# Gate stage of the ViT block: fp16 one-hot count matmuls fused over experts, vector-engine constant setup reordered, and the wait for the second-layer weights relocated

A Trainium2 kernel in raw Bass, reviewed for correctness before it was run.

## The reference

~~~python
import numpy as np
import jax
import jax.numpy as jnp
def _softmax(x, axis=-1):
    return jax.nn.softmax(x, axis=axis)
def _gelu(x):
    return jax.nn.gelu(x, approximate=True)
def _silu(x):
    return jax.nn.silu(x)
def _sigmoid(x):
    return jax.nn.sigmoid(x)
def _layernorm(x, axis=-1, eps=1e-05):
    m = jnp.mean(x, axis=axis, keepdims=True)
    v = jnp.var(x, axis=axis, keepdims=True)
    return (x - m) / jnp.sqrt(v + eps)
def _scatter_add(tgt, idx, src, axis=0):
    return tgt.at[idx].add(src)
def _segment_sum(src, seg, n):
    return jax.ops.segment_sum(src, seg, n)
kernel_name = 'mk_vit_tower_cls_d1_tok_img768_r4_be69f2'
def setup_inputs(seed: int=0):
    np.random.seed(seed)
    _w = jnp.asarray
    def _rec_inputs():
        import jax
        import jax.numpy as jnp
        _rk = jax.random.key(seed)
        x = -0.00016672 + 0.999947 * jax.random.normal(jax.random.fold_in(_rk, 1), (128, 3, 224, 224), jnp.float32)
        cls_tok = 0.02 * jax.random.normal(jax.random.fold_in(_rk, 5), (1, 1, 192), jnp.float32)
        return (x, cls_tok)
    x, cls_tok = _rec_inputs()
    def _L0_tok_setup():
        import jax, jax.numpy as jnp
        import numpy as np
        B, C, H, W = (64, 3, 96, 96)
        PS = 16
        PATCH_DIM = C * PS * PS
        EMBED_DIM = 192
        def patchify(x):
            b, c, h, w = x.shape
            n_p = h // PS
            p = x.reshape(b, c, n_p, PS, n_p, PS)
            p = p.transpose(0, 1, 2, 4, 3, 5)
            p = p.reshape(b, c, n_p * n_p, PS * PS)
            p = p.transpose(0, 2, 1, 3)
            return p.reshape(b, n_p * n_p, c * PS * PS)
        key = jax.random.key(seed)
        k1, k2, k3 = jax.random.split(key, 3)
        x = jax.random.normal(k1, (B, C, H, W), dtype=jnp.float32)
        scale = 1.0 / np.sqrt(PATCH_DIM)
        W_proj = jax.random.uniform(k2, (EMBED_DIM, PATCH_DIM), dtype=jnp.float32, minval=-scale, maxval=scale)
        b_proj = jax.random.uniform(k3, (EMBED_DIM,), dtype=jnp.float32, minval=-scale, maxval=scale)
        return {'x': x, 'W_proj': W_proj, 'b_proj': b_proj}
    _L0_tok_all = _L0_tok_setup()
    _L0_tok_in = {k: v for k, v in _L0_tok_all.items() if k in ('W_proj', 'b_proj')}
    del _L0_tok_all
    def _L0_attn_setup():
        import jax, jax.numpy as jnp
        import numpy as np
        SEQ_LEN = 1024
        EMB = 3
        FILTER_ORDER = 16
        CH = 192
        BATCH = 16
        SHIFT = 0.0
        MODULATE = True
        USE_BIAS = True
        FAST_DECAY_PCT = 0.3
        SLOW_DECAY_PCT = 1.5
        TARGET = 0.01
        def _pos_emb(L):
            t = jnp.linspace(0.0, 1.0, L)
            bands = (EMB - 1) // 2
            t_rescaled = jnp.linspace(0.0, float(L - 1), L)
            w = 2.0 * jnp.pi * t_rescaled / L
            f = jnp.linspace(0.0001, float(max(bands - 1, 0)), bands)
            z_c = jnp.exp(-1j * f[None, :] * w[:, None])
            z = jnp.concatenate([t[:, None], jnp.real(z_c), jnp.imag(z_c)], axis=-1)
            return (z.astype(jnp.float32), t.astype(jnp.float32))
        def _implicit_filter(L, w1, b1, w2, b2, w3, b3, freq, deltas_abs):
            z, t = _pos_emb(L)
            h = jnp.sin(freq * (z @ w1.T + b1))
            h = jnp.sin(freq * (h @ w2.T + b2))
            h = h @ w3.T + b3
            if MODULATE:
                decay = jnp.exp(-t[:, None] * deltas_abs[None, :])
                h = h * (decay + SHIFT)
            return h
        def fft_conv(u, k):
            seqlen = u.shape[-2]
            fft_size = 2 * seqlen
            u_f = jnp.fft.rfft(u.astype(jnp.float32), n=fft_size, axis=-2)
            k_f = jnp.fft.rfft(k.astype(jnp.float32), n=fft_size, axis=-2) / fft_size
            y = jnp.fft.irfft(u_f * k_f, n=fft_size, axis=-2)[..., :seqlen, :]
            return y.astype(u.dtype)
        key = jax.random.key(seed)
        ks = jax.random.split(key, 8)
        u = jax.random.normal(ks[0], (BATCH, SEQ_LEN, CH), dtype=jnp.float32)
        w1 = jax.random.normal(ks[1], (FILTER_ORDER, EMB), dtype=jnp.float32) * 0.5
        b1 = jax.random.normal(ks[2], (FILTER_ORDER,), dtype=jnp.float32) * 0.1
        w2 = jax.random.normal(ks[3], (FILTER_ORDER, FILTER_ORDER), dtype=jnp.float32) * 0.25
        b2 = jax.random.normal(ks[4], (FILTER_ORDER,), dtype=jnp.float32) * 0.1
        w3 = jax.random.normal(ks[5], (CH, FILTER_ORDER), dtype=jnp.float32) * 0.25
        b3 = jax.random.normal(ks[6], (CH,), dtype=jnp.float32) * 0.1
        freq = jnp.ones((FILTER_ORDER,), dtype=jnp.float32)
        max_decay = np.log(TARGET) / FAST_DECAY_PCT
        min_decay = np.log(TARGET) / SLOW_DECAY_PCT
        deltas_abs = jnp.abs(jnp.linspace(min_decay, max_decay, CH)).astype(jnp.float32)
        bias = jax.random.normal(ks[7], (CH,), dtype=jnp.float32)
        return {'u': u, 'w1': w1, 'b1': b1, 'w2': w2, 'b2': b2, 'w3': w3, 'b3': b3, 'freq': freq, 'deltas_abs': deltas_abs, 'bias': bias}
    _L0_attn_all = _L0_attn_setup()
    _L0_attn_in = {k: v for k, v in _L0_attn_all.items() if k in ('w1', 'b1', 'w2', 'b2', 'w3', 'b3', 'freq', 'deltas_abs', 'bias')}
    del _L0_attn_all
    def _L0_ffn_setup():
        import jax, jax.numpy as jnp
        import numpy as np
        B, T, E = (2, 256, 192)
        H = 768
        N_EXP = 4
        key = jax.random.key(seed)
        ks = jax.random.split(key, 8)
        s_e = 1.0 / np.sqrt(E)
        s_h = 1.0 / np.sqrt(H)
        return {'x': jax.random.normal(ks[0], (B, T, E), dtype=jnp.float32), 'Wg': jax.random.uniform(ks[1], (E, N_EXP), minval=-s_e, maxval=s_e, dtype=jnp.float32), 'bg': jax.random.uniform(ks[2], (N_EXP,), minval=-s_e, maxval=s_e, dtype=jnp.float32), 'W1': jax.random.uniform(ks[3], (N_EXP, E, H), minval=-s_e, maxval=s_e, dtype=jnp.float32), 'b1': jax.random.uniform(ks[4], (N_EXP, H), minval=-s_e, maxval=s_e, dtype=jnp.float32), 'W2': jax.random.uniform(ks[5], (N_EXP, H, E), minval=-s_h, maxval=s_h, dtype=jnp.float32), 'b2': jax.random.uniform(ks[6], (N_EXP, E), minval=-s_h, maxval=s_h, dtype=jnp.float32)}
    _L0_ffn_all = _L0_ffn_setup()
    _L0_ffn_in = {k: v for k, v in _L0_ffn_all.items() if k in ('Wg', 'bg', 'W1', 'b1', 'W2', 'b2')}
    del _L0_ffn_all
    return {'x': x, 'cls_tok': cls_tok, 'L0_tok_W_proj': _L0_tok_in['W_proj'], 'L0_tok_b_proj': _L0_tok_in['b_proj'], 'L0_attn_w1': _L0_attn_in['w1'], 'L0_attn_b1': _L0_attn_in['b1'], 'L0_attn_w2': _L0_attn_in['w2'], 'L0_attn_b2': _L0_attn_in['b2'], 'L0_attn_w3': _L0_attn_in['w3'], 'L0_attn_b3': _L0_attn_in['b3'], 'L0_attn_freq': _L0_attn_in['freq'], 'L0_attn_deltas_abs': _L0_attn_in['deltas_abs'], 'L0_attn_bias': _L0_attn_in['bias'], 'L0_ffn_Wg': _L0_ffn_in['Wg'], 'L0_ffn_bg': _L0_ffn_in['bg'], 'L0_ffn_W1': _L0_ffn_in['W1'], 'L0_ffn_b1': _L0_ffn_in['b1'], 'L0_ffn_W2': _L0_ffn_in['W2'], 'L0_ffn_b2': _L0_ffn_in['b2']}
def reference(x, cls_tok, L0_tok_W_proj, L0_tok_b_proj, L0_attn_w1, L0_attn_b1, L0_attn_w2, L0_attn_b2, L0_attn_w3, L0_attn_b3, L0_attn_freq, L0_attn_deltas_abs, L0_attn_bias, L0_ffn_Wg, L0_ffn_bg, L0_ffn_W1, L0_ffn_b1, L0_ffn_W2, L0_ffn_b2):
    import jax
    import jax.numpy as jnp
    def _L0_tok_ref(x, W_proj, b_proj):
        import jax, jax.numpy as jnp
        import numpy as np
        B, C, H, W = (64, 3, 96, 96)
        PS = 16
        PATCH_DIM = C * PS * PS
        EMBED_DIM = 192
        def patchify(x):
            b, c, h, w = x.shape
            n_p = h // PS
            p = x.reshape(b, c, n_p, PS, n_p, PS)
            p = p.transpose(0, 1, 2, 4, 3, 5)
            p = p.reshape(b, c, n_p * n_p, PS * PS)
            p = p.transpose(0, 2, 1, 3)
            return p.reshape(b, n_p * n_p, c * PS * PS)
        patches = patchify(x)
        return jnp.einsum('bnd,ed->bne', patches, W_proj) + b_proj
    def _L0_attn_ref(u, w1, b1, w2, b2, w3, b3, freq, deltas_abs, bias):
        import jax, jax.numpy as jnp
        import numpy as np
        SEQ_LEN = 1024
        EMB = 3
        FILTER_ORDER = 16
        CH = 192
        BATCH = 16
        SHIFT = 0.0
        MODULATE = True
        USE_BIAS = True
        FAST_DECAY_PCT = 0.3
        SLOW_DECAY_PCT = 1.5
        TARGET = 0.01
        def _pos_emb(L):
            t = jnp.linspace(0.0, 1.0, L)
            bands = (EMB - 1) // 2
            t_rescaled = jnp.linspace(0.0, float(L - 1), L)
            w = 2.0 * jnp.pi * t_rescaled / L
            f = jnp.linspace(0.0001, float(max(bands - 1, 0)), bands)
            z_c = jnp.exp(-1j * f[None, :] * w[:, None])
            z = jnp.concatenate([t[:, None], jnp.real(z_c), jnp.imag(z_c)], axis=-1)
            return (z.astype(jnp.float32), t.astype(jnp.float32))
        def _implicit_filter(L, w1, b1, w2, b2, w3, b3, freq, deltas_abs):
            z, t = _pos_emb(L)
            h = jnp.sin(freq * (z @ w1.T + b1))
            h = jnp.sin(freq * (h @ w2.T + b2))
            h = h @ w3.T + b3
            if MODULATE:
                decay = jnp.exp(-t[:, None] * deltas_abs[None, :])
                h = h * (decay + SHIFT)
            return h
        def fft_conv(u, k):
            seqlen = u.shape[-2]
            fft_size = 2 * seqlen
            u_f = jnp.fft.rfft(u.astype(jnp.float32), n=fft_size, axis=-2)
            k_f = jnp.fft.rfft(k.astype(jnp.float32), n=fft_size, axis=-2) / fft_size
            y = jnp.fft.irfft(u_f * k_f, n=fft_size, axis=-2)[..., :seqlen, :]
            return y.astype(u.dtype)
        L = u.shape[-2]
        k = _implicit_filter(L, w1, b1, w2, b2, w3, b3, freq, deltas_abs)
        y = fft_conv(u, k)
        if USE_BIAS:
            y = y + u * bias
        return y
    def _L0_ffn_ref(x, Wg, bg, W1, b1, W2, b2):
        import jax, jax.numpy as jnp
        import numpy as np
        B, T, E = (2, 256, 192)
        H = 768
        N_EXP = 4
        gate_logits = jnp.einsum('bte,en->btn', x, Wg) + bg
        top = jnp.argmax(gate_logits, axis=-1)
        h = jax.nn.gelu(jnp.einsum('bte,neh->nbth', x, W1) + b1[:, None, None, :], approximate=False)
        y = jnp.einsum('nbth,nhe->nbte', h, W2) + b2[:, None, None, :]
        onehot = jax.nn.one_hot(top, N_EXP, dtype=x.dtype)
        out = jnp.einsum('nbte,btn->bte', y, onehot)
        return out
    h = _L0_tok_ref(x, L0_tok_W_proj, L0_tok_b_proj)
    h = jnp.concatenate([jnp.broadcast_to(cls_tok, (h.shape[0], 1, h.shape[2])), h], axis=1)
    h = h + _L0_attn_ref(_layernorm(h, axis=-1), L0_attn_w1, L0_attn_b1, L0_attn_w2, L0_attn_b2, L0_attn_w3, L0_attn_b3, L0_attn_freq, L0_attn_deltas_abs, L0_attn_bias)
    h = h + _L0_ffn_ref(_layernorm(h, axis=-1), L0_ffn_Wg, L0_ffn_bg, L0_ffn_W1, L0_ffn_b1, L0_ffn_W2, L0_ffn_b2)
    return h
_drawn_inputs = setup_inputs
def setup_inputs(seed=0):
    import zlib
    import numpy as np
    out = dict(_drawn_inputs(seed))
    spreads = {'L0_attn_freq': (1.0, 0.6)}
    factors = {'L0_attn_w1': 18.589,
     'L0_attn_b1': 26.782,
     'L0_attn_w2': 47.408,
     'L0_attn_b2': 65.865,
     'L0_attn_w3': 16.861,
     'L0_attn_b3': 53.464,
     'L0_attn_deltas_abs': 200.0,
     'L0_ffn_b1': 4.427,
     'L0_ffn_b2': 3.041}
    for name, (base, spread) in spreads.items():
        noise = np.random.default_rng([zlib.crc32(name.encode()), seed]).standard_normal(out[name].shape)
        drawn = base * np.exp(spread * noise) if base else spread * noise
        out[name] = jnp.asarray(drawn.astype(out[name].dtype))
    for name, factor in factors.items():
        out[name] = (out[name] * factor).astype(out[name].dtype)
    return out
~~~

## The kernel before

This version passed the check below.

Parts that the change does not touch are left out, as marked.

~~~python
from contextlib import ExitStack
import math
import concourse.bass as bass
from concourse import mybir
P = 128
F32 = mybir.dt.float32
F16 = mybir.dt.float16
I32 = mybir.dt.int32
ALU = mybir.AluOpType
ACT = mybir.ActivationFunctionType
AX_X = mybir.AxisListType.X
B, IC, IMG = 128, 3, 224
PS = 16
G = IMG // PS
L = 1 + G * G
D = 192
E = 4
HID = 768
FO = 16
EPS = 1e-5
KC = IC * PS * PS // P
ROWS = 8
CHUNK = ROWS * IMG
HALF = G // 2
HT = HALF * P
CG = 4
NCG = D // CG
L1 = L - P
PADDED = P - 1 + L
SKEW_SLOTS = 4
ROW = 196
STAT0, STAT1, TOKEN = 192, 193, 194
TS = 256
NB = HID // P
WAVES = (82, 115)
TG = 4
PB = 2 * D // P
BY_ACT = (3, 2)
AHEAD = 5
WSCALE = 64.0
LOW = 64
NOWHERE = 1 << 20
MAGIC = 1.5 * 2.0 ** 23
WAVE_TILES = tuple((n * P + E * (TS - 1)) // TS for n in WAVES)
NT = sum(WAVE_TILES)
W1F = E * HID
W2F = E * NB * D
WF = 2 * W1F + W2F
SEND, SEND_FIRST = 3, 8
assert SEND_FIRST + SEND * WAVE_TILES[0] >= 2 * WAVE_TILES[1]
assert sum(WAVES) == L and WAVE_TILES[0] % 4 == 0 and TG % 2 == 0
def vit_block(nc, x, cls_tok, wprojT, b_proj, zT, trow, fw1T, fw2T, fw3T, fcols, f3cols,
              w_gate, b_gate, w1, b1c, w2, b2, ident_d, triu_d, tokno_d, padno_d, tileno_d, out):
    kpad = nc.dram_tensor("kpad", (D, PADDED), F32).ap()
    wsplit = nc.dram_tensor("wsplit", (P, 2 * WF), F16).ap()
    rows = nc.dram_tensor("rows", (NT * TS, ROW), F32).ap()
    out_rows = out.rearrange("b t c -> (b t) c")
    x_chunks = x.rearrange("b c (r y) w -> b c r (y w)", y=ROWS)
    with ExitStack() as whole:
        def sem(name):
            return whole.enter_context(nc.semaphore(name))
        def sb(stack, name, shape, dt=F32):
            return stack.enter_context(nc.sbuf_tensor(name, shape, dt))
        H = sb(whole, "H", [P, L, ROW])
# ... lines 65 to 68 left out
        stage_b(nc, sem, sb, H, ident, kpad)
        stage_c(nc, sem, sb, H, Hflat, ident, w_gate, b_gate, b1c, b2, triu_d, tokno_d, padno_d, tileno_d,
                wsplit, rows, out_rows)
def stage_a(nc, sem, sb, H, Hflat, ident, x_chunks, cls_tok, wprojT, b_proj, zT, trow, fw1T, fw2T, fw3T,
            fcols, f3cols, w1, w2, ident_d, kpad, wsplit):
    with ExitStack() as st:
        xr = sb(st, "xr", [P, KC, CHUNK])
        xh = sb(st, "xh", [P, 2, HT], F16)
        xl = sb(st, "xl", [P, 2, HT], F16)
        wp = sb(st, "wp", [P, 2, KC, D], F16)
        bp = sb(st, "bp", [P, D])
        bn = sb(st, "bn", [P, HALF, 6])
        tp = [st.enter_context(nc.psum_tensor(f"tp{i}", [P, 1024], F32)) for i in range(2)]
        acc = st.enter_context(nc.psum_tensor("acc", [P, 8, 256], F32))
# ... lines 83 to 107 left out
 sem(s) for s in ("turned", "high", "low", "half_acc", "bn_done", "stats_done"))
# ... lines 109 to 116 left out
        def _(sp):
            sp.dma_start(ident[:, :], ident_d).then_inc(consts_in, 16)
            for dst, src in ((z_s, zT), (t_s, trow.partition_broadcast(96)), (fw1_s, fw1T), (fw2_s, fw2T),
                             (fw3_s, fw3T), (fc, fcols), (f3[:, 0:6], f3cols)):
                sp.dma_start(dst, src).then_inc(consts_in, 16)
            sp.dma_start(bp[:, :], b_proj.partition_broadcast(P)).then_inc(consts_in, 16)
            sp.dma_start(wp_raw, wprojT.rearrange("(k p) e -> p k e", p=P)).then_inc(consts_in, 16)
            for k in range(KC):
# ... lines 125 to 134 left out
        def _(act):
            act.dma_start(H[:, 0, 0:D], cls_tok.partition_broadcast(P)).then_inc(cls_in, 16)
            act.dma_start(w_raw[:, 0:W1F].rearrange("p (e h) -> p e h", e=E),
                          w1[:, 0:P, :].rearrange("e c h -> c e h")).then_inc(wraw_in, 16)
# ... lines 139 to 143 left out
            act.wait_ge(consts_in, 16 * 10)
            act.activation(wp[:, 0, :, :], wp_raw, ACT.Copy, scale=WSCALE).then_inc(wsp_hi, 1)
            for n in range(2):
                act.wait_ge(f_dve, 7 * n + 7)
# ... lines 148 to 151 left out
            act.wait_ge(wraw_in, 64)
            act.activation(w_hl[:, 0, :], w_raw, ACT.Copy, scale=WSCALE).then_inc(wsp_hi, 1)
            act.wait_ge(wsp_lo, 2)
            act.dma_start(wsplit, w_hl.rearrange("p h f -> p (h f)")).then_inc(wsplit_out, 16)
# ... lines 156 to 178 left out
        def _(pe):
            pe.wait_ge(consts_in, 16 * 10)
            pe.matmul(tp[0][0:FO, 0:L], fw1_s, z_s, start=True, stop=True).then_inc(f_mm, 1)
            pe.wait_ge(f_act, 1)
            pe.matmul(tp[1][0:FO, 0:L], fw2_s, hid, start=True, stop=True).then_inc(f_mm, 1)
            pe.wait_ge(f_act, 2)
            for h in range(2):
                pe.matmul(tp[0][0:96, 512 * h:512 * h + L], fw3_s[:, 96 * h:96 * h + 96], hid,
                          start=True, stop=True).then_inc(f_mm, 1)
            pe.wait_ge(f_dve, 18)
            pe.wait_ge(wsp_lo, 1)
            def turn(n, q):
# ... lines 191 to 194 left out
                for i in range(HALF):
                    piece = xp[n % 2][i // 4]
                    mm = pe.transpose(tp[n % 2][:, i * P:(i + 1) * P], piece[:, i % 4 * P:i % 4 * P + P], ident[:, :])
                mm.then_inc(turned, 1)
            def project(n, q, hn):
                k, s = n % KC, n % 2
                pe.wait_ge(high, q + 1)
                pe.wait_ge(low, q + 1)
                for i in range(HALF):
# ... lines 204 to 212 left out
                    if i in (3, HALF - 1):
                        mm.then_inc(half_acc, 1)
            turn(0, 0)
            with pe.Fori(0, G - 1) as gy:
# ... lines 217 to 230 left out
        def _(dve):
# ... lines 232 to 238 left out
            dve.scalar_tensor_tensor(wp[:, 1, :, :], wp_raw, WSCALE, wp[:, 0, :, :], ALU.mult,
                                     ALU.subtract).then_inc(wsp_lo, 1)
            for n in range(2):
                dve.wait_ge(f_mm, n + 1)
# ... lines 243 to 263 left out
            dve.scalar_tensor_tensor(w_hl[:, 1, :], w_raw, WSCALE, w_hl[:, 0, :], ALU.mult,
                                     ALU.subtract).then_inc(wsp_lo, 1)
            def pairs(v):
                return v.rearrange("p t (h s) -> p t h s", h=2)[:, :, :, 1:3]
# ... lines 268 to 272 left out
            def low_part(n, q):
                dve.wait_ge(high, q + 1)
                dve.tensor_tensor(xl[:, n % 2, :], tp[n % 2][:, 0:HT], xh[:, n % 2, :], ALU.subtract).then_inc(low, 1)
            def tokens_out(hn, t0):
                for i0, i1, c in ((0, 4, 1), (4, HALF, 2)):
# ... lines 278 to 291 left out
            SHARE = (0, 2, 3, 5, 6, 7)
# ... lines 293 to 332 left out
def stage_b(nc, sem, sb, H, ident, kpad):
    with ExitStack() as st:
# ... lines 335 to 343 left out
        tp0 = st.enter_context(nc.psum_tensor("tp0b", [P, 2, 512], F32))
        tp1 = st.enter_context(nc.psum_tensor("tp1b", [L1, 2, 512], F32))
        yps = st.enter_context(nc.psum_tensor("yps", [P, 2, CG, 256], F32))
# ... lines 347 to 405 left out
        def _(pool):
            pool.wait_ge(ln1, 2)
            def centre(g, s):
                wait(pool, normed, g - 1)
                pool.tensor_tensor(dif[:, s, :, :], Hc[:, bass.ds(CG * g, CG), :],
                                   m1[:, :].rearrange("p (o t) -> p o t", o=1).to_broadcast([P, CG, L]),
                                   ALU.subtract).then_inc(centred, 1)
            centre(0, 0)
            centre(1, 1)
# ... lines 415 to 432 left out
        def _(pe):
            def turn(g, s):
                pe.wait_ge(normed, g + 1)
                wait(pe, evac0, 2 * (g - 1))
                for c in range(CG):
                    pe.transpose(tp0[:, s, c * P:(c + 1) * P], u[:, s, c, L1:L], ident[:, :])
                    mm = pe.transpose(tp1[:, s, c * P:(c + 1) * P], u[:, s, c, 0:L1], ident[:, :])
                mm.then_inc(turned, 1)
            def convolve(g, s, slot, uses):
                pe.wait_ge(evac0, 2 * g + 2)
                pe.wait_ge(skew_in[slot], 16 * uses)
                wait(pe, added, g - 1)
                for c in range(CG):
# ... lines 446 to 449 left out
                    mm = pe.matmul(o[:, P:L], uT1[:, s, t], skew[0:L1, slot, c, P - L1:P], start=False, stop=True,
                                   skip_group_check=True)
                mm.then_inc(conv, 1)
            turn(0, 0)
            turn(1, 1)
# ... lines 455 to 467 left out
GROUPS = tuple((n + TG - 1) // TG for n in WAVES)
# ... lines 469 to 488 left out
def waits(eng, constant, *counts):
    counts = [(sem, value if isinstance(value, int) else eng.to_reg(value)) for sem, value in counts]
    eng.wait_ge(*constant)
    for sem, value in counts:
        wait(eng, sem, value)
def wait(eng, sem, value):
    if isinstance(value, int) and value <= 0:
        return
    eng.wait_ge(sem, value)
def stage_c(nc, sem, sb, H, Hflat, ident, w_gate, b_gate, b1c, b2, triu_d, tokno_d, padno_d, tileno_d,
            wsplit, rows, out_rows):
    with ExitStack() as st:
        w1s = sb(st, "w1s", [P, 2, 2 * W1F], F16)
        b1s = sb(st, "b1s", [P, E * NB])
        b2s = sb(st, "b2s", [P, E, D])
        dest = [sb(st, f"dest{w}", [P, n], I32) for w, n in enumerate(WAVES)]
        paddest = [sb(st, f"paddest{w}", [P, 8], I32) for w in range(2)]
        padrow = sb(st, "padrow", [P, ROW])
        experts = sb(st, "experts", [1, NT], I32)
        gate_stack = ExitStack()
        gs = gate_stack
        NW = max(P, *WAVES)
        wg_raw = sb(gs, "wg_raw", [P, PB, 2 * E])
        wg = sb(gs, "wg", [P, PB, 2, 2 * E], F16)
        bg = sb(gs, "bg", [P, E])
        triu = sb(gs, "triu", [P, P])
        ones = sb(gs, "ones", [P, NW])
        padno = sb(gs, "padno", [P, 8])
        padpos = sb(gs, "padpos", [P, 8])
        padt = sb(gs, "padt", [P, 8])
        tileno = sb(gs, "tileno", [1, NT])
        tilee = sb(gs, "tilee", [1, NT])
        tilet = sb(gs, "tilet", [1, NT])
        tokno = sb(gs, "tokno", [P, L], I32)
        bn = sb(gs, "bn2", [P, L, 6])
        v2 = sb(gs, "v2", [P, NW])
        t2 = sb(gs, "t2", [P, NW])
        xn4 = sb(gs, "xn4", [P, 2, TG, D])
        hTh = sb(gs, "hTh", [P, 2, TG // 2 * PB * P], F16)
        hTl = sb(gs, "hTl", [P, 2, TG // 2 * PB * P], F16)
        lg = (xn4[:, :, :, :].rearrange("p s i c -> p (s i c)")[:, 0:(NW + NW % 2) * E]
              .rearrange("p (t e) -> p t e", e=E))
        oh = sb(gs, "oh", [P, E, NW])
        pos = sb(gs, "pos", [P, E, NW])
        mx = sb(gs, "mx", [P, NW])
        cnt = sb(gs, "cnt", [P, 8 * E])
        gate_stack.close()
        w2s = sb(st, "w2s", [P, 2, W2F], F16)
        at = [0]
        def take(shape, dt=F32, parts=P):
            n = math.prod(shape) * (1 if dt != F16 else 2) // (1 if dt != F16 else 4)
            v = Hflat[0:parts, at[0]:at[0] + n]
            at[0] += n
            assert at[0] <= WAVES[0] * ROW
            if dt != F32:
                v = v.bitcast(dt)
# ... lines 545 to 547 left out
        xn = take([2, 2, D])
        xT = take([2, 2 * TS], F16)
        xTl = take([2, TS], F16)
        gel = take([NB, TS])
        gh = take([2, NB, TS], F16)
        gl = take([2, NB, TS], F16)
        z = take([2, 2, ROW])
        zi = [take([2]).bitcast(I32) for s in range(2)]
        ps = st.enter_context(nc.psum_tensor("cps", [P, 8, 512], F32))
        cc, w1_in, w2_in, sorted0, sorted1 = (sem(s) for s in ("c_consts", "w1_in", "w2_in", "sorted0", "sorted1"))
# ... lines 558 to 569 left out
        def turned_tokens(s):
            return ps[:, 2 * s:2 * s + 2, :].rearrange("p a b -> p (a b)")[:, 0:TG // 2 * PB * P]
        def token_row(g, i, w):
            t = TG * (g - sum(GROUPS[:w])) + sum(WAVES[:w]) + i
            return H[:, bass.ds(t, 1), :].rearrange("p o c -> p (o c)")
        def expert_of(eng, i):
            return eng.value_load(experts[0:1, bass.ds(i, 1)]).with_bounds(min_val=0, max_val=E - 1)
        def x_rows(i):
            return rows[bass.ds(TS * i, TS), :].rearrange("(p j) c -> p (j c)", j=2)
        def send(pool, w, n0, n1):
            for n in range(n0, n1):
                t = n - WAVES[w]
                source, place = ((H[:, sum(WAVES[:w]) + n, :], dest[w][:, n:n + 1]) if t < 0 else
                                 (padrow[:, :], paddest[w][:, t:t + 1]))
                pool.indirect_dma_start(out=rows, out_offset=bass.IndirectOffsetOnAxis(ap=place, axis=0),
                                        in_=source, in_offset=None, bounds_check=NT * TS - 1,
                                        oob_is_err=False).then_inc((sorted0, sorted1)[w], 16)
        @block.sync
        def _(sp):
            for dst, src in ((wg_raw[:, :, :], w_gate),
                             (bg[:, :], b_gate.partition_broadcast(P)), (triu[:, :], triu_d),
                             (padno[:, :], padno_d), (tileno[:, :], tileno_d), (tokno[:, :], tokno_d),
                             (b1s[:, :], b1c),
                             (b2s[:, :, :].rearrange("p e c -> p (e c)"),
                              b2.rearrange("e c -> (e c)").partition_broadcast(P))):
                sp.dma_start(dst, src).then_inc(cc, 16)
            for h in range(2):
                sp.dma_start(w1s[:, h, :], wsplit[:, h * WF:h * WF + 2 * W1F]).then_inc(w1_in, 16)
            def load(i, s):
                wait(sp, xn_ready, i - 3)
                wait(sp, z_done, i - 3)
                sp.dma_start(xt[:, s, :, :].rearrange("p j c -> p (j c)"), x_rows(i)).then_inc(x_in[s], 16)
            n0 = WAVE_TILES[0]
            sp.wait_ge(sorted0, 16 * 2 * WAVE_TILES[0])
            for i in range(4):
                if i == 3:
                    sp.wait_ge(ready[1], 1)
                    for h in range(2):
                        sp.dma_start(w2s[:, h, :], wsplit[:, h * WF + 2 * W1F:(h + 1) * WF]).then_inc(w2_in, 16)
                load(i, i)
            with sp.Fori(1, n0 // 4) as it:
                for s in range(4):
                    load(4 * it + s, s)
            sp.wait_ge(sorted1, 16 * 2 * WAVE_TILES[1])
            with sp.Fori(n0 // 4, NT // 4) as it:
                for s in range(4):
                    load(4 * it + s, s)
            for i in range(NT // 4 * 4, NT):
                load(i, i % 4)
        @block.vector
        def _(dve):
            n = [0]
            def step(ins):
                ins.then_inc(g_step, 1)
                n[0] += 1
                dve.wait_ge(g_step, n[0])
            def stats(t):
                dve.bn_stats(bn[:, bass.ds(t, 1), :].rearrange("p o s -> p (o s)"),
                             H[:, bass.ds(t, 1), 0:D].rearrange("p o c -> p (o c)")).then_inc(g_bn, 1)
            with dve.Fori(0, WAVES[0] // 9) as it:
                for i in range(9):
                    stats(9 * it + i)
            for t in range(WAVES[0] // 9 * 9, WAVES[0]):
                stats(t)
            dve.wait_ge(cc, 16 * 8)
            step(dve.memset(padrow[:, :], 0.0))
            step(dve.tensor_scalar(padrow[:, TOKEN:TOKEN + 1].bitcast(I32), padrow[:, 0:1], float(NOWHERE), None, ALU.add))
            step(dve.memset(ones[:, :], 1.0))
            step(dve.tensor_copy(H[:, :, TOKEN].bitcast(I32), tokno[:, :]))
            dve.wait_ge(wg_high, 1)
            dve.scalar_tensor_tensor(wg[:, :, 1, :], wg_raw[:, :, :], WSCALE, wg[:, :, 0, :], ALU.mult,
                                     ALU.subtract).then_inc(wg_low, 1)
            t0, tile0 = 0, 0
            for w, nw in enumerate(WAVES):
                nt = WAVE_TILES[w]
                dve.wait_ge(g_bn, t0 + nw)
                mean, var = H[:, t0:t0 + nw, STAT0], H[:, t0:t0 + nw, STAT1]
                v, t_, r = v2[:, 0:nw], t2[:, 0:nw], mx[:, 0:nw]
                m_even, s_even, m_odd, s_odd = (bn[:, t0:t0 + nw, c] for c in (1, 2, 4, 5))
                step(dve.tensor_tensor(t_, m_even, m_odd, ALU.subtract))
                step(dve.scalar_tensor_tensor(t_, t_, 0.25 * D, t_, ALU.mult, ALU.mult))
                step(dve.tensor_tensor(v, s_even, s_odd, ALU.add))
                step(dve.tensor_tensor(v, v, t_, ALU.add))
                step(dve.tensor_tensor(mean, m_even, m_odd, ALU.add))
                step(dve.tensor_scalar(mean, mean, 0.5, None, ALU.mult))
                dve.tensor_scalar(v, v, 1.0 / D, EPS, ALU.mult, ALU.add).then_inc(stats_ready, 1)
                dve.wait_ge(g_sqrt, w + 1)
                step(dve.reciprocal(r, t_))
                step(dve.tensor_tensor(t_, r, r, ALU.mult))
                step(dve.tensor_tensor(t_, t_, v, ALU.mult))
                step(dve.tensor_scalar(t_, t_, -0.5, 1.5, ALU.mult, ALU.add))
                step(dve.tensor_tensor(r, r, t_, ALU.mult))
                step(dve.tensor_tensor(t_, mean, r, ALU.mult))
                step(dve.tensor_scalar(var, t_, -1.0, None, ALU.mult))
                dve.tensor_copy(mean, r).then_inc(stats_ready, 1)
                def group(g, s, k, ahead, w=w):
                    if w == 1 and ahead:
                        normalise(g + 1, 1 - s, ahead)
                    dve.wait_ge(g_high, g + 1)
                    wait(dve, g_logit, g - 1)
                    dve.tensor_tensor(hTl[:, s, :], turned_tokens(s), hTh[:, s, :], ALU.subtract).then_inc(g_low, 1)
                    if w == 0:
                        for i in range(AHEAD):
                            stats(AHEAD * g + WAVES[0] + i)
                def normalise(g, s, k=TG):
                    wait(dve, g_turn, g - 1)
                    for i in range(BY_ACT[1], k):
# ... lines 677 to 684 left out
                if w == 0:
                    for t in range(WAVES[0] + AHEAD * GROUPS[0], L):
                        stats(t)
                dve.wait_ge(g_logit, sum(GROUPS[:w + 1]))
                lw, np_ = lg[:, 0:nw, :], (nw + 1) // 2
                parts = (ps[:, 4:6, :].rearrange("p a b -> p (a b)")[:, 0:4 * E * np_]
                         .rearrange("p (t h e) -> p t h e", h=2, e=2 * E))
                lp = lg[:, 0:2 * np_, :].rearrange("p (t s) e -> p t (s e)", s=2)
                step(dve.tensor_copy(lp, parts[:, :, 1, :]))
                step(dve.tensor_tensor(lp, parts[:, :, 0, :], lp, ALU.add))
                step(dve.scalar_tensor_tensor(lw, lw, 1 / WSCALE, bg[:, :].rearrange("p (o e) -> p o e", o=1)
                                              .to_broadcast([P, nw, E]), ALU.mult, ALU.add))
                step(dve.tensor_reduce(mx[:, 0:nw], lw, AX_X, ALU.max))
                step(dve.tensor_tensor(lw, lw, mx[:, 0:nw].rearrange("p (t o) -> p t o", o=1).to_broadcast([P, nw, E]), ALU.is_ge))
                step(dve.tensor_copy(oh[:, 0, 0:nw], lw[:, :, 0]))
                step(dve.tensor_copy(mx[:, 0:nw], lw[:, :, 0]))
                for e in range(1, E - 1):
                    step(dve.tensor_tensor(oh[:, e, 0:nw], lw[:, :, e], mx[:, 0:nw], ALU.is_gt))
                    step(dve.tensor_tensor(mx[:, 0:nw], lw[:, :, e], mx[:, 0:nw], ALU.max))
                dve.tensor_tensor(oh[:, E - 1, 0:nw], lw[:, :, E - 1], mx[:, 0:nw], ALU.is_gt).then_inc(oh_ready, 1)
                dve.wait_ge(cnt_ready, w + 1)
                before = ps[:, 4:6, :].rearrange("p a (b t) -> p (a b) t", b=2)
                column = ps[:, 6:8, :].rearrange("p a (b t) -> p (a b) t", b=2)
                for e in range(E):
                    step(dve.tensor_tensor_scan(pos[:, e, 0:nw], ones[:, 0:nw], column[:, e, 0:nw], 0.0, ALU.mult, ALU.add))
                tot, size, end, base, gap, pad_at = (cnt[:, E * k:E * k + E] for k in range(6))
                step(dve.tensor_copy(tot, pos[:, :, nw - 1]))
                step(dve.tensor_scalar(size, tot, 1.0 / TS, (TS - 1.0) / TS - 0.5 + 0.5 / TS, ALU.mult, ALU.add))
                step(dve.tensor_scalar(size, size, MAGIC, None, ALU.add))
                step(dve.tensor_scalar(size, size, MAGIC, float(TS), ALU.subtract, ALU.mult))
                step(dve.tensor_tensor_scan(end, ones[:, 0:E], size, 0.0, ALU.mult, ALU.add))
                step(dve.tensor_tensor(base, end, size, ALU.subtract))
                step(dve.tensor_tensor(gap, size, tot, ALU.subtract))
                step(dve.tensor_tensor_scan(pad_at, ones[:, 0:E], gap, 0.0, ALU.mult, ALU.add))
                pw = pos[:, :, 0:nw]
                step(dve.tensor_tensor(pw, pw, column[:, :, 0:nw], ALU.subtract))
                step(dve.tensor_tensor(pw, before[:, :, 0:nw], pw, ALU.add))
                step(dve.tensor_tensor(pw, pw, base.rearrange("p (e o) -> p e o", o=1).to_broadcast([P, E, nw]), ALU.add))
                step(dve.tensor_tensor(pw, pw, oh[:, :, 0:nw], ALU.mult))
                step(dve.tensor_reduce(v, pw.rearrange("p e t -> p t e"), AX_X, ALU.add))
                step(dve.tensor_scalar(dest[w][:, :], v, float(TS * tile0), None, ALU.add))
                step(dve.tensor_scalar(padpos[:, :], padno[:, :], tot[:, 0:1], None, ALU.add))
                for e in range(1, E):
                    step(dve.tensor_scalar(padt[:, :], padno[:, :], pad_at[:, e - 1:e], tot[:, e:e + 1], ALU.is_ge, ALU.mult))
                    step(dve.tensor_tensor(padpos[:, :], padpos[:, :], padt[:, :], ALU.add))
                step(dve.tensor_scalar(paddest[w][:, :], padpos[:, :], float(TS * tile0), None, ALU.add))
                te, tt, tn = (a[:, tile0:tile0 + nt] for a in (tilee, tilet, tileno))
                step(dve.tensor_scalar(te, tn, base[0:1, 1:2], None, ALU.is_ge))
                for e in range(2, E):
                    step(dve.tensor_scalar(tt, tn, base[0:1, e:e + 1], None, ALU.is_ge))
                    step(dve.tensor_tensor(te, te, tt, ALU.add))
                dve.tensor_copy(experts[:, tile0:tile0 + nt], te).then_inc(ready[w], 1)
                dve.wait_ge(ready[w], 1)
                t0 += nw
                tile0 += nt
            def split_x(i, s):
                dve.wait_ge(xT_high, i + 1)
                dve.tensor_tensor(xTl[:, s, :], ps[:, 7, 0:TS], xT[:, s, 0:TS], ALU.subtract).then_inc(xT_low, 1)
                dve.tensor_tensor(xT[0:LOW, s, TS:2 * TS], ps[LOW:P, 7, TS:2 * TS], xT[LOW:P, s, TS:2 * TS],
                                  ALU.subtract).then_inc(xT_low, 1)
            def split_h(i, s, b):
                dve.wait_ge(gel_done, NB * i + b + 2)
# ... lines 747 to 749 left out
                dve.tensor_tensor(gl[:, s, b:b + 2, :], gel[:, b:b + 2, :], gh[:, s, b:b + 2, :],
                                  ALU.subtract).then_inc(gs_done, 1)
            def output(i, s):
                dve.wait_ge(y_done, i + 1)
                dve.wait_ge(z_done, i + 1)
                dve.scalar_tensor_tensor(z[:, s, :, 0:D], ps[:, 5 + s, :].rearrange("p (j c) -> p j c", j=2)[:, :, 0:D],
                                         1 / WSCALE, z[:, s, :, 0:D], ALU.mult, ALU.add).then_inc(o_done, 1)
            def tile(i, r, it, first=False, last=False):
                split_h(i, r % 2, 0)
                if not last:
# ... lines 760 to 768 left out
        def _(act):
            act.wait_ge(cc, 16 * 8)
            act.activation(wg[:, :, 0, :], wg_raw[:, :, :], ACT.Copy, scale=WSCALE).then_inc(wg_high, 1)
            for w, nw in enumerate(WAVES):
                act.wait_ge(stats_ready, 2 * w + 1)
                act.activation(t2[:, 0:nw], v2[:, 0:nw], ACT.Sqrt).then_inc(g_sqrt, 1)
                act.wait_ge(stats_ready, 2 * w + 2)
                def normalise(g, s, k=TG, w=w):
                    wait(act, g_turn, g - 1)
                    for i in range(min(k, BY_ACT[w])):
# ... lines 779 to 799 left out
            def high_x(i, s):
                act.wait_ge(xT_turned, i + 1)
                wait(act, g1_done, NB * (i - 1))
                act.activation(xT[:, s, :], ps[:, 7, :], ACT.Copy).then_inc(xT_high, 1)
            def gelu(i, b, r, ex):
                bank = (2 * r + b) % 4
                act.wait_ge(g1_done, NB * i + b + 1)
                wait(act, gs_done, NB // 2 * (i - 1) + b // 2 + 1)
                act.activation(gel[:, b, :], ps[:, bank, 0:TS], ACT.Gelu,
                               bias=b1s[:, bass.ds(NB * ex + b, 1)], scale=1 / WSCALE).then_inc(gel_done, 1)
            def tile(i, r, it, first=False, last=False):
                ex = expert_of(act, i)
                for b in range(NB):
# ... lines 813 to 823 left out
        def _(pe):
            pe.wait_ge(cc, 16 * 8)
            pe.wait_ge(wg_low, 1)
            for w, nw in enumerate(WAVES):
                def turn(g, s, k=TG, w=w):
                    pe.wait_ge(g_norm, g + 1)
                    if k > BY_ACT[w]:
                        pe.wait_ge((g_norm_pool, g_norm_dve)[w], g - sum(GROUPS[:w]) + 1)
                    wait(pe, g_high, g - 1)
                    wait(pe, g_low, g - 1)
                    for i in range((k + 1) // 2 * PB):
                        mm = pe.transpose(turned_tokens(s)[:, i * P:(i + 1) * P],
                                          xn4[:, s, :, :].rearrange("p i c -> p (i c)")[:, i * P:(i + 1) * P], ident[:, :])
                    mm.then_inc(g_turn, 1)
                def logits(g, s, k=TG, w=w):
                    pe.wait_ge(g_low, g + 1)
                    tb = TG * (g - sum(GROUPS[:w]))
                    psl = ps[:, 4:6, :].rearrange("p a b -> p (a b)")
                    for i in range((k + 1) // 2 * PB):
                        blk, n, c = slice(i * P, (i + 1) * P), i % PB, 2 * E * tb + 4 * E * (i // PB)
                        pe.matmul(psl[:, bass.ds(c, 4 * E)], hTh[:, s, blk], wg[:, n, :, :].rearrange("p h e -> p (h e)"),
                                  start=(n == 0), stop=False, skip_group_check=True)
                        mm = pe.matmul(psl[:, bass.ds(c, 2 * E)], hTl[:, s, blk], wg[:, n, 0, :],
                                       start=False, stop=(n == PB - 1), skip_group_check=True)
                    mm.then_inc(g_logit, 1)
                g0 = sum(GROUPS[:w])
                if w:
                    pe.wait_ge(ready[w - 1], 1)
                def group(g, s, k, ahead):
                    if ahead:
                        turn(g + 1, 1 - s, ahead)
                    logits(g, s, k)
                turn(g0, g0 % 2)
                gate_groups(pe, w, group)
                pe.wait_ge(oh_ready, w + 1)
                before = ps[:, 4:6, :].rearrange("p a (b t) -> p (a b) t", b=2)
                column = ps[:, 6:8, :].rearrange("p a (b t) -> p (a b) t", b=2)
                for e in range(E):
                    pe.matmul(before[:, e, 0:nw], triu[:, :], oh[:, e, 0:nw], start=True, stop=True, skip_group_check=True)
                    mm = pe.matmul(column[:, e, 0:nw], ones[:, 0:P], oh[:, e, 0:nw], start=True, stop=True, skip_group_check=True)
                mm.then_inc(cnt_ready, 1)
            pe.wait_ge(ready[1], 1)
            pe.wait_ge(w1_in, 32)
            def turn_x(i, s):
                pe.wait_ge(xn_ready, i + 1)
                wait(pe, xT_high, i)
                wait(pe, xT_low, 2 * i)
                for j in range(2):
                    pe.transpose(ps[:, 7, j * P:(j + 1) * P], xn[:, s, j, 0:P], ident[:, :])
                    mm = pe.transpose(ps[:, 7, TS + j * P:TS + (j + 1) * P], xn[:, s, j, LOW:D], ident[:, :])
                mm.then_inc(xT_turned, 1)
            def layer1(i, b, r, s, ex):
                bank = (2 * r + b) % 4
                wait(pe, gel_done, NB * i + b - 3)
                o = ps[:, bank, 0:TS]
                for n, (h, part, mov) in enumerate(((0, 0, xT[:, s, 0:TS]), (1, 0, xT[:, s, 0:TS]), (0, 0, xTl[:, s, :]),
                                                    (0, 1, xT[:, s, TS:2 * TS]), (1, 1, xT[:, s, TS:2 * TS]))):
                    mm = pe.matmul(o, w1s[:, h, bass.ds(ex * HID + part * W1F + b * P, P)], mov,
                                   start=(n == 0), stop=(n == 4))
                mm.then_inc(g1_done, 1)
            def layer2(i, b, s, ex):
                if b == 0:
                    wait(pe, o_done, i - 1)
                if b % 2 == 0:
                    pe.wait_ge(gs_done, NB // 2 * i + b // 2 + 1)
                for j in range(2):
                    t = slice(j * P, (j + 1) * P)
                    o = ps[:, 5 + s, j * TS:j * TS + D]
                    for n, (g, h) in enumerate(((gh, 0), (gh, 1), (gl, 0))):
                        mm = pe.matmul(o, g[:, s, b, t], w2s[:, h, bass.ds(ex * (NB * D) + b * D, D)],
                                       start=(b == 0 and j == 0 and n == 0), stop=(b == NB - 1 and n == 2),
                                       skip_group_check=True)
                if b == NB - 1:
                    mm.then_inc(y_done, 1)
            def tile(i, r, it, first=False, last=False):
                ex, prev = carried if r else (expert_of(pe, i), None if first else expert_of(pe, i - 1))
                for b in range(NB):
                    layer1(i, b, r, r % 2, ex)
                    if b == 4 and not last:
                        pe.wait_ge(xT_low, 2 * i + 4)
                    if not first:
                        layer2(i - 1, b, (r + 1) % 2, prev)
                    if b == 1 and not last:
                        turn_x(i + 1, (r + 1) % 2)
                        if r < 3:
                            carried[:] = expert_of(pe, i + 1), ex
            carried = [None, None]
            turn_x(0, 0)
            pe.wait_ge(w2_in, 32)
            pe.wait_ge(xT_low, 2)
            tile_loop(pe, tile)
            prev = expert_of(pe, NT - 1)
            for b in range(NB):
                layer2(NT - 1, b, (NT - 1) % 2, prev)
        @block.gpsimd
        def _(pool):
            def normalise(g, s, k=TG):
                waits(pool, (stats_ready, 2), (g_turn, g - 1))
                for i in range(BY_ACT[0], k):
                    row = token_row(g, i, 0)
                    pool.tensor_tensor(xn4[:, s, i, :], row[:, 0:D], row[:, STAT0:STAT0 + 1].to_broadcast([P, D]),
                                       ALU.mult).then_inc(g_scaled, 1)
                    waits(pool, (stats_ready, 2), (g_scaled, (TG - BY_ACT[0]) * g + i - BY_ACT[0] + 1))
                    a = pool.tensor_tensor(xn4[:, s, i, :], xn4[:, s, i, :], row[:, STAT1:STAT1 + 1].to_broadcast([P, D]),
                                           ALU.add)
# ... lines 929 to 934 left out
            pool.wait_ge(ready[0], 1)
            send(pool, 0, 0, 2 * WAVE_TILES[0])
            def residual(i, x_slot, s, uses):
                ex = expert_of(pool, i)
                waits(pool, (ready[1], 1), (x_in[x_slot], 16 * uses), (scattered[s], uses_scatter(i, s)))
                bias = b2s[:, bass.ds(ex, 1), :].to_broadcast([P, 2, D])
                pool.tensor_copy(zi[s], xt[:, x_slot, :, TOKEN].bitcast(I32)).then_inc(zi_done, 1)
                pool.tensor_tensor(z[:, s, :, 0:D], xt[:, x_slot, :, 0:D], bias, ALU.add).then_inc(z_done, 1)
            def uses_scatter(i, s):
                return 32 * (i // 2) if isinstance(i, int) else 16 * (i - s)
            def store(i, s):
                waits(pool, (ready[1], 1), (o_done, i + 1), (zi_done, i + 1))
                for j in range(2):
                    pool.indirect_dma_start(out=out_rows, out_offset=bass.IndirectOffsetOnAxis(ap=zi[s][:, j:j + 1], axis=0),
                                            in_=z[:, s, j, 0:D], in_offset=None, bounds_check=B * L - 1,
                                            oob_is_err=False).then_inc(scattered[s], 16)
            def tile(i, r, it, first=False, last=False):
                residual(i, r, r % 2, it + 1)
                if not first:
# ... lines 954 to 965 left out
def kernel(x, cls_tok, L0_tok_W_proj, L0_tok_b_proj, L0_attn_w1, L0_attn_b1, L0_attn_w2, L0_attn_b2, L0_attn_w3,
# ... lines 967 to 998 left out
    args = {n: nc.dram_tensor(n, v.shape, mybir.dt.from_np(v.dtype), kind="ExternalInput").ap() for n, v in arrays.items()}
    out = nc.dram_tensor("out", (B, L, D), F32, kind="ExternalOutput").ap()
# ... lines 1001 to 1003 left out
~~~

## The change

The change shortens the routing phase. The eight fp32 counting matmuls per wave become two fp16 ones over a contiguous `(e t)` one-hot, which is exact because every operand is 0 or 1. Constant setup on the vector engine now runs while the scalar engine computes the square root, and the statistics loop is unrolled further. The tensor engine waits for `w2s` only at the first second-layer matmul, so layer 1 of tile 0 overlaps that load.

~~~diff
--- before.py
+++ after.py
@@ -47,9 +47,9 @@
 W2F = E * NB * D
 WF = 2 * W1F + W2F
 SEND, SEND_FIRST = 3, 8
 assert SEND_FIRST + SEND * WAVE_TILES[0] >= 2 * WAVE_TILES[1]
-assert sum(WAVES) == L and WAVE_TILES[0] % 4 == 0 and TG % 2 == 0
+assert sum(WAVES) == L and WAVE_TILES[0] % 4 == 0 and TG % 2 == 0 and E * max(WAVES) <= 512
 def vit_block(nc, x, cls_tok, wprojT, b_proj, zT, trow, fw1T, fw2T, fw3T, fcols, f3cols,
               w_gate, b_gate, w1, b1c, w2, b2, ident_d, triu_d, tokno_d, padno_d, tileno_d, out):
     kpad = nc.dram_tensor("kpad", (D, PADDED), F32).ap()
     wsplit = nc.dram_tensor("wsplit", (P, 2 * WF), F16).ap()
@@ -510,9 +510,11 @@
         NW = max(P, *WAVES)
         wg_raw = sb(gs, "wg_raw", [P, PB, 2 * E])
         wg = sb(gs, "wg", [P, PB, 2, 2 * E], F16)
         bg = sb(gs, "bg", [P, E])
-        triu = sb(gs, "triu", [P, P])
+        triu_raw = sb(gs, "triu_raw", [P, P])
+        triu = sb(gs, "triu", [P, P], F16)
+        ones16 = sb(gs, "ones16", [P, P], F16)
         ones = sb(gs, "ones", [P, NW])
         padno = sb(gs, "padno", [P, 8])
         padpos = sb(gs, "padpos", [P, 8])
         padt = sb(gs, "padt", [P, 8])
@@ -527,9 +529,9 @@
         hTh = sb(gs, "hTh", [P, 2, TG // 2 * PB * P], F16)
         hTl = sb(gs, "hTl", [P, 2, TG // 2 * PB * P], F16)
         lg = (xn4[:, :, :, :].rearrange("p s i c -> p (s i c)")[:, 0:(NW + NW % 2) * E]
               .rearrange("p (t e) -> p t e", e=E))
-        oh = sb(gs, "oh", [P, E, NW])
+        oh = [sb(gs, f"oh{w}", [P, E, n], F16) for w, n in enumerate(WAVES)]
         pos = sb(gs, "pos", [P, E, NW])
         mx = sb(gs, "mx", [P, NW])
         cnt = sb(gs, "cnt", [P, 8 * E])
         gate_stack.close()
@@ -586,9 +588,9 @@
                                         oob_is_err=False).then_inc((sorted0, sorted1)[w], 16)
         @block.sync
         def _(sp):
             for dst, src in ((wg_raw[:, :, :], w_gate),
-                             (bg[:, :], b_gate.partition_broadcast(P)), (triu[:, :], triu_d),
+                             (bg[:, :], b_gate.partition_broadcast(P)), (triu_raw[:, :], triu_d),
                              (padno[:, :], padno_d), (tileno[:, :], tileno_d), (tokno[:, :], tokno_d),
                              (b1s[:, :], b1c),
                              (b2s[:, :, :].rearrange("p e c -> p (e c)"),
                               b2.rearrange("e c -> (e c)").partition_broadcast(P))):
@@ -625,21 +627,13 @@
                 dve.wait_ge(g_step, n[0])
             def stats(t):
                 dve.bn_stats(bn[:, bass.ds(t, 1), :].rearrange("p o s -> p (o s)"),
                              H[:, bass.ds(t, 1), 0:D].rearrange("p o c -> p (o c)")).then_inc(g_bn, 1)
-            with dve.Fori(0, WAVES[0] // 9) as it:
-                for i in range(9):
-                    stats(9 * it + i)
-            for t in range(WAVES[0] // 9 * 9, WAVES[0]):
+            with dve.Fori(0, WAVES[0] // 20) as it:
+                for i in range(20):
+                    stats(20 * it + i)
+            for t in range(WAVES[0] // 20 * 20, WAVES[0]):
                 stats(t)
-            dve.wait_ge(cc, 16 * 8)
-            step(dve.memset(padrow[:, :], 0.0))
-            step(dve.tensor_scalar(padrow[:, TOKEN:TOKEN + 1].bitcast(I32), padrow[:, 0:1], float(NOWHERE), None, ALU.add))
-            step(dve.memset(ones[:, :], 1.0))
-            step(dve.tensor_copy(H[:, :, TOKEN].bitcast(I32), tokno[:, :]))
-            dve.wait_ge(wg_high, 1)
-            dve.scalar_tensor_tensor(wg[:, :, 1, :], wg_raw[:, :, :], WSCALE, wg[:, :, 0, :], ALU.mult,
-                                     ALU.subtract).then_inc(wg_low, 1)
             t0, tile0 = 0, 0
             for w, nw in enumerate(WAVES):
                 nt = WAVE_TILES[w]
                 dve.wait_ge(g_bn, t0 + nw)
@@ -652,8 +646,19 @@
                 step(dve.tensor_tensor(v, v, t_, ALU.add))
                 step(dve.tensor_tensor(mean, m_even, m_odd, ALU.add))
                 step(dve.tensor_scalar(mean, mean, 0.5, None, ALU.mult))
                 dve.tensor_scalar(v, v, 1.0 / D, EPS, ALU.mult, ALU.add).then_inc(stats_ready, 1)
+                if w == 0:
+                    dve.wait_ge(cc, 16 * 8)
+                    step(dve.memset(padrow[:, :], 0.0))
+                    step(dve.tensor_scalar(padrow[:, TOKEN:TOKEN + 1].bitcast(I32), padrow[:, 0:1], float(NOWHERE), None, ALU.add))
+                    step(dve.memset(ones[:, :], 1.0))
+                    step(dve.memset(ones16[:, :], 1.0))
+                    step(dve.tensor_copy(triu[:, :], triu_raw[:, :]))
+                    step(dve.tensor_copy(H[:, :, TOKEN].bitcast(I32), tokno[:, :]))
+                    dve.wait_ge(wg_high, 1)
+                    dve.scalar_tensor_tensor(wg[:, :, 1, :], wg_raw[:, :, :], WSCALE, wg[:, :, 0, :], ALU.mult,
+                                             ALU.subtract).then_inc(wg_low, 1)
                 dve.wait_ge(g_sqrt, w + 1)
                 step(dve.reciprocal(r, t_))
                 step(dve.tensor_tensor(t_, r, r, ALU.mult))
                 step(dve.tensor_tensor(t_, t_, v, ALU.mult))
@@ -695,19 +700,18 @@
                 step(dve.scalar_tensor_tensor(lw, lw, 1 / WSCALE, bg[:, :].rearrange("p (o e) -> p o e", o=1)
                                               .to_broadcast([P, nw, E]), ALU.mult, ALU.add))
                 step(dve.tensor_reduce(mx[:, 0:nw], lw, AX_X, ALU.max))
                 step(dve.tensor_tensor(lw, lw, mx[:, 0:nw].rearrange("p (t o) -> p t o", o=1).to_broadcast([P, nw, E]), ALU.is_ge))
-                step(dve.tensor_copy(oh[:, 0, 0:nw], lw[:, :, 0]))
+                step(dve.tensor_copy(oh[w][:, 0, :], lw[:, :, 0]))
                 step(dve.tensor_copy(mx[:, 0:nw], lw[:, :, 0]))
                 for e in range(1, E - 1):
-                    step(dve.tensor_tensor(oh[:, e, 0:nw], lw[:, :, e], mx[:, 0:nw], ALU.is_gt))
+                    step(dve.tensor_tensor(oh[w][:, e, :], lw[:, :, e], mx[:, 0:nw], ALU.is_gt))
                     step(dve.tensor_tensor(mx[:, 0:nw], lw[:, :, e], mx[:, 0:nw], ALU.max))
-                dve.tensor_tensor(oh[:, E - 1, 0:nw], lw[:, :, E - 1], mx[:, 0:nw], ALU.is_gt).then_inc(oh_ready, 1)
+                dve.tensor_tensor(oh[w][:, E - 1, :], lw[:, :, E - 1], mx[:, 0:nw], ALU.is_gt).then_inc(oh_ready, 1)
                 dve.wait_ge(cnt_ready, w + 1)
-                before = ps[:, 4:6, :].rearrange("p a (b t) -> p (a b) t", b=2)
-                column = ps[:, 6:8, :].rearrange("p a (b t) -> p (a b) t", b=2)
+                before, column = (ps[:, b, 0:E * nw].rearrange("p (e t) -> p e t", e=E) for b in (4, 6))
                 for e in range(E):
-                    step(dve.tensor_tensor_scan(pos[:, e, 0:nw], ones[:, 0:nw], column[:, e, 0:nw], 0.0, ALU.mult, ALU.add))
+                    step(dve.tensor_tensor_scan(pos[:, e, 0:nw], ones[:, 0:nw], column[:, e, :], 0.0, ALU.mult, ALU.add))
                 tot, size, end, base, gap, pad_at = (cnt[:, E * k:E * k + E] for k in range(6))
                 step(dve.tensor_copy(tot, pos[:, :, nw - 1]))
                 step(dve.tensor_scalar(size, tot, 1.0 / TS, (TS - 1.0) / TS - 0.5 + 0.5 / TS, ALU.mult, ALU.add))
                 step(dve.tensor_scalar(size, size, MAGIC, None, ALU.add))
@@ -716,12 +720,12 @@
                 step(dve.tensor_tensor(base, end, size, ALU.subtract))
                 step(dve.tensor_tensor(gap, size, tot, ALU.subtract))
                 step(dve.tensor_tensor_scan(pad_at, ones[:, 0:E], gap, 0.0, ALU.mult, ALU.add))
                 pw = pos[:, :, 0:nw]
-                step(dve.tensor_tensor(pw, pw, column[:, :, 0:nw], ALU.subtract))
-                step(dve.tensor_tensor(pw, before[:, :, 0:nw], pw, ALU.add))
+                step(dve.tensor_tensor(pw, pw, column, ALU.subtract))
+                step(dve.tensor_tensor(pw, before, pw, ALU.add))
                 step(dve.tensor_tensor(pw, pw, base.rearrange("p (e o) -> p e o", o=1).to_broadcast([P, E, nw]), ALU.add))
-                step(dve.tensor_tensor(pw, pw, oh[:, :, 0:nw], ALU.mult))
+                step(dve.tensor_tensor(pw, pw, oh[w][:, :, :], ALU.mult))
                 step(dve.tensor_reduce(v, pw.rearrange("p e t -> p t e"), AX_X, ALU.add))
                 step(dve.tensor_scalar(dest[w][:, :], v, float(TS * tile0), None, ALU.add))
                 step(dve.tensor_scalar(padpos[:, :], padno[:, :], tot[:, 0:1], None, ALU.add))
                 for e in range(1, E):
@@ -855,14 +859,12 @@
                     logits(g, s, k)
                 turn(g0, g0 % 2)
                 gate_groups(pe, w, group)
                 pe.wait_ge(oh_ready, w + 1)
-                before = ps[:, 4:6, :].rearrange("p a (b t) -> p (a b) t", b=2)
-                column = ps[:, 6:8, :].rearrange("p a (b t) -> p (a b) t", b=2)
-                for e in range(E):
-                    pe.matmul(before[:, e, 0:nw], triu[:, :], oh[:, e, 0:nw], start=True, stop=True, skip_group_check=True)
-                    mm = pe.matmul(column[:, e, 0:nw], ones[:, 0:P], oh[:, e, 0:nw], start=True, stop=True, skip_group_check=True)
-                mm.then_inc(cnt_ready, 1)
+                hot = oh[w][:, :, :].rearrange("p e t -> p (e t)")
+                pe.matmul(ps[:, 4, 0:E * nw], triu[:, :], hot, start=True, stop=True, skip_group_check=True)
+                pe.matmul(ps[:, 6, 0:E * nw], ones16[:, :], hot, start=True, stop=True,
+                          skip_group_check=True).then_inc(cnt_ready, 1)
             pe.wait_ge(ready[1], 1)
             pe.wait_ge(w1_in, 32)
             def turn_x(i, s):
                 pe.wait_ge(xn_ready, i + 1)
@@ -882,8 +884,10 @@
                                    start=(n == 0), stop=(n == 4))
                 mm.then_inc(g1_done, 1)
             def layer2(i, b, s, ex):
                 if b == 0:
+                    if isinstance(i, int) and i == 0:
+                        pe.wait_ge(w2_in, 32)
                     wait(pe, o_done, i - 1)
                 if b % 2 == 0:
                     pe.wait_ge(gs_done, NB // 2 * i + b // 2 + 1)
                 for j in range(2):
@@ -908,9 +912,8 @@
                         if r < 3:
                             carried[:] = expert_of(pe, i + 1), ex
             carried = [None, None]
             turn_x(0, 0)
-            pe.wait_ge(w2_in, 32)
             pe.wait_ge(xT_low, 2)
             tile_loop(pe, tile)
             prev = expert_of(pe, NT - 1)
             for b in range(NB):
~~~

## The check

The check is the build for the chip, then a run in the instruction-level simulator with its race detector on. The run must end, and the outputs must be finite and agree with the reference within bounds. The ways it can end:

A. it passes
B. a data race: two accesses to the same memory (SBUF, PSUM or DRAM) that nothing orders, a PSUM bank conflict among them
C. a semaphore race: a wait that different increments can meet, or an increment or clear that is not ordered with a wait and can change what the wait sees
D. deadlock or hang: instructions wait on each other for ever, whether the build finds the cycle, the simulator stops, or the run times out
E. NaN or inf turns up in an output or on the way
F. wrong values: finite, but they differ from the reference by more than the check allows
G. a read of memory that was never written or still holds another tile's data, or an access out of bounds
H. the build refuses the kernel: no space, an operand or instruction that the hardware rules do not allow, or a check of the builder such as low-precision accumulation
I. the chip stops the program with an error

## The review, before the run

**Relocated `w2_in` wait (least trusted).** The wait now sits in `layer2` under `isinstance(i, int) and i == 0`. `layer2(0, 0, ...)` is reached from tile 1 through `layer2(i - 1, ...)`, so tile 1 must be traced with a Python integer. `tile_loop` is not shown.
- The helpers imply peeling: `wait` skips only integer values that are not positive, and `uses_scatter` tests for `int`. `sp` also peels four loads before `Fori(1, n0 // 4)`.
- If tile 1 had a register index, no wait would be emitted and `w2s` would race with its DMA.
- With peeling, the wait for 32 matches the two DMAs of 16 each, and it precedes every `w2s` read in PE order.
- There is no cycle. `sp` issues the `w2s` loads after loads 0 to 2 and `ready[1]`, and none of those needs a tile to finish.

**`w2s` over the closed gate stack.** The load follows `ready[1]`, which is the last gate operation on DVE. PE's reads of `oh[1]`, `triu` and `ones16` finish before `cnt_ready`, which DVE waits on first. Tile 0 now overlaps this DMA, but it reads `xn`, `xT`, `gel` and `w1s`, which lie in the wave-0 part of `H` or in `st`.

**PSUM.** The Trainium skill's PSUM page limits one matmul output to 512 fp32 columns in one bank. The widths are 4·82 = 328 and 4·115 = 460, so banks 4 and 6 each hold one result.
- Bank 4 held logits. DVE copies `parts` out before `oh_ready`, and PE waits `oh_ready, w + 1` before overwriting.
- Wave 1 logits wait for `ready[0]`, which follows every read of `before` and `column`.
- The tile phase waits for `ready[1]`. `high_x` reads all of bank 7, and `turn_x` writes all 512 columns.
- `cnt_ready` is on the second matmul only. Per the skill's TensorE page, matmuls complete in program order, so it covers the first.

**Layout and numerics.** `oh[w]` is `[P, E, n]`, so `p (e t)` is contiguous and the DVE view `p (e t) -> p e t` inverts it. The stationary operands keep their meaning. Zeros and ones are exact in fp16, and accumulation is fp32. Mixed fp32 and fp16 inputs to `tensor_tensor` already occur in the `hTl` subtraction. All columns read are written.

**Reordered constants.**
- Before `cc`, DVE touches only `bn`, `v2`, `t2` and the data and statistics columns of `H`, so it needs no constant there.
- ACT raises `wg_high` before it waits for `stats_ready` 1, so DVE's wait for `wg_high` closes no cycle.
- ACT's square root touches `v2` and `t2`; the moved writes touch `padrow`, `ones`, `ones16`, `triu`, the token column and `wg`. They are disjoint.
- ACT and Pool read `H` only after `stats_ready` 2, which follows those steps.
- `ones16` and `triu` are stepped before `wg_low` and `oh_ready`, both of which PE waits for.
- `padrow` and the token column are read by `send` after `ready[0]`.
- `g_step` stays consistent because `n[0]` counts in DVE program order.

**Statistics loop.** 82 // 20 = 4 trips give 80 tokens, plus 2 in the tail, so `g_bn` reaches 82 as before.

**Space.** `triu_raw`, `triu` and `ones16` take 1024 bytes where `triu` took 512. `oh` falls from 2048 to 656 + 920 = 1576. The net growth is 40 bytes before padding. The visible tensors of this stage, with `ident` at an assumed 512 bytes, come to about 210,950 bytes. The skill's SBUF page gives about 208 KiB usable, or 212,992, so roughly 2 KB remains.

**Builder rules.** Both fp16 matmuls have matching dtypes and write fp32 PSUM. Each DVE instruction has at most one PSUM input. `E * max(WAVES) <= 512` holds.

Chances: A 0.91, B 0.03, C 0.01, D 0.01, E 0.005, F 0.01, G 0.005, H 0.02, I 0.00.

Forecast: A

## The result

The version passed the check.

## Which parts matter

Each of these was run through the same check:

- the change without its part at lines 590 to 641 (from `(bg[:, :], b_gate.partition_broadcast(P)), (triu[:, :], triu_d),`) of the kernel before: was refused by the build ("ValueError: only gpsimd can initiate dmas that cast (dtypes that differ, or float32r to float32r), but attempted to cast in_=AP(tensor=DRamTensorHandle(name='triu_d', shape=VecI64([128, 128]), dtype=dt.float32, base_partition=0, manual_sbuf_range=None, manual_base_name=None, donated_from=None), offset=0, ap=[[128, 128], [1, 128]], const_val=None, runtime_checks=(), dep_tracking_offset=None) to out=AP(tensor=SBTensorHandle(name='triu', shape=VecI64([128, 128]), dtype=dt.float16, base_partition=0, manual_sbuf_range=None, manual_base_name=None, donated_from")

## Why

The check settles that the version builds, ends, agrees with the reference and raises no race. The mechanisms below come from the printed code, except the first, which a run decides.

**The staged triangle matrix.** `triu` became F16 while `triu_d` stayed float32. The new `triu_raw` takes the DMA, and `step(dve.tensor_copy(triu[:, :], triu_raw[:, :]))` converts on the vector engine. The run without the part at lines 590 to 641 kept `(triu[:, :], triu_d)` on the sync queue. The build refused it: "only gpsimd can initiate dmas that cast". That part also holds the longer statistics loop and the removal of the old setup block. The build stopped at the cast, so that run says nothing about either.

**PSUM widths and reuse.** Each fused matmul writes `E * nw` columns, 4·82 = 328 and 4·115 = 460, into bank 4 or bank 6. Both are within the new assertion `E * max(WAVES) <= 512`.
- The logits in `parts` take 16·41 = 656 or 16·58 = 928 columns, so they span banks 4 and 5. Both vector reads of `parts` are stepped before `oh_ready`, and PE waits `pe.wait_ge(oh_ready, w + 1)` before it overwrites bank 4.
- Wave 1 writes logits only after `pe.wait_ge(ready[w - 1], 1)`, which follows the last vector read of `before` and `column`. The order does not rest on that wait alone: `logits` also waits for `g_low`, which the printed vector code raises for wave 1 only after its wave 0 steps.

**One-hot layout.** `oh[w]` is `[P, E, n]` with n equal to the wave, so `p e t -> p (e t)` has no gaps. The vector engine reads the result back with `p (e t) -> p e t`. A shared `[P, E, NW]` tile would hold unused columns between experts. The operands are 0 and 1, so fp16 holds them exactly, and the result lands in the F32 tensor `ps`.

**Moved constants.** The vector engine waits for `wg_high` inside wave 0. The scalar engine raises it in code order before `act.wait_ge(stats_ready, 2 * w + 1)`, so no cycle forms. The moved writes share no bytes with `v2` and `t2`, which the square root uses. `ones16` and `triu` are stepped before `wg_low` and `oh_ready`, and PE waits for both.

**The `w2_in` wait.** The two `w2s` loads add 32, and `pe.wait_ge(w2_in, 32)` now precedes the first `layer2` in PE's order, if tile 1 reaches it with a Python integer. With a register index, `isinstance(i, int)` would be false and no wait would be emitted. None of the printed lines then orders the load against the reads (not run). `tile_loop` is left out above, so the peeling is inferred from the clean race detector.

**`w2s` over the gate tensors.** `w2s` is created after `gate_stack.close()`, which lets it reuse their space. The load follows `sp.wait_ge(ready[1], 1)`. That increment comes after the vector engine's `cnt_ready` wait, and so after PE's last reads of `oh[1]`, `triu` and `ones16`.

The evidence does not show the SBUF margin left, nor any time saved.

## On a chip

The pass leaves open how the run behaves on a chip, including whether the fused fp16 matmuls and the later `w2_in` wait save any time. No chip run or timing is shown. The ordering argument rests on the code's semaphore waits and on matmuls completing in program order.

## The review in hindsight

The forecast of A was right. Two steps decided it. One was counting the fused widths 328 and 460 against one bank and following `oh_ready`, `cnt_ready` and `ready` around the reuse. The other was tracing the moved wait to "`layer2(0, 0, ...)` is reached from tile 1", with the plain statement that `tile_loop` is not shown.

There are two real flaws. The review never took up the load of the fp32 `triu_d`. Its "Builder rules" paragraph covers matmul dtypes and PSUM inputs but no DMA, yet the run with that part left out was refused on exactly this point. The diff line `(triu_raw[:, :], triu_d)` and the later `tensor_copy` would have closed the question.

"Bank 4 held logits" is also too narrow, since `parts` spans `ps[:, 4:6, :]` and its 656 or 928 columns reach bank 5. This does no harm, because the new matmuls write only banks 4 and 6 and the reads of `parts` precede `oh_ready`.

## What to carry to other kernels

When a constant tile changes to a narrower dtype, check the DMA that fills it. The run above shows that a casting DMA from the sync queue is refused, so such a load can go through a raw tile and an on-chip copy, as here, or be issued from gpsimd. When several matmuls are fused into one, count the output columns against the bank, and check that the matmul's output layout and the read-back view use the same stride. When a wait moves under a Python-level condition, trace which call reaches it and whether its index is an integer there.
